# GRU with group norms and a four-direction selective scan

A Trainium2 kernel in raw Bass, and a series of changes to it. Each change is traced through the code, then its result is given.

The kernel runs a GRU over 196 tokens, adds its projected output to the input, applies a group norm, an input projection and a depthwise convolution, and spills `x1`, `z` and `xc` per image pair to DRAM. The last phase loops over 16 pairs, and each pair runs four scan directions of 12 groups, so a running group index `G` counts 48 per pair. For each group the Tensor engine spreads projected rows into PSUM, the Vector engine multiplies (`m1`), scans and multiplies again (`m3`), the Scalar engine supplies decays, and the Tensor engine reduces into banks 4 and 5. The normalisation, gating, output projection and residual of each pair but the last are interleaved into the early groups of the next pair. Each engine follows its own program, and only semaphore counts such as `bb_ready`, `m1_done`, `red_done` and `o_ready` order one engine against another.

## The inputs

The reference program's inputs, by name, type and shape:

~~~text
x: float32 [32, 14, 14, 384]
L0_conv_Wx: float32 [1152, 384]
L0_conv_bx: float32 [1152]
L0_conv_Wh: float32 [1152, 384]
L0_conv_bh: float32 [1152]
L0_conv_Wp: float32 [384, 384]
L1_conv_in_proj_w: float32 [384, 384]
L1_conv_conv_w: float32 [192, 1, 3, 3]
L1_conv_conv_b: float32 [192]
L1_conv_x_proj_w: float32 [4, 56, 192]
L1_conv_dt_projs_w: float32 [4, 192, 24]
L1_conv_dt_projs_b: float32 [4, 192]
L1_conv_A_logs: float32 [768, 16]
L1_conv_Ds: float32 [768]
L1_conv_out_norm_g: float32 [192]
L1_conv_out_norm_b: float32 [192]
L1_conv_out_proj_w: float32 [384, 192]
~~~

## The kernel

This version passes the check below. Parts that the changes do not touch are left out, as marked.

~~~python
from contextlib import ExitStack
import concourse.bass as bass
from concourse import mybir
F32 = mybir.dt.float32
BF16 = mybir.dt.bfloat16
ALU = mybir.AluOpType
ACT = mybir.ActivationFunctionType
B, H, W, C = 32, 14, 14, 384
T = H * W
KC = C // 128
NJ = 4
CJ = C // NJ
SEQ = KC * B
G3 = 3 * CJ
GN = 12
PAIRS = B // 2
DI = C // 2
N = 16
R = 24
K4 = 4
T2 = 2 * T
TC = 3 * T
GRP = 12
GC = 4 * T
RING = 3
EPS = 1e-5
A_LOG_MAX = 88.72
SMALL = 0.022
P_CW, P_CB, P_DTB, P_AL, P_DS, P_G, P_B = 0, 9, 10, 14, 78, 82, 83
NP = 84
def build(nc, x_seq, x_pair, wx, wh, bx, bh, wp, win, par, xproj, dtproj, wout, out):
    x1_dram = nc.dram_tensor("x1_dram", [PAIRS, 128, KC * T2], F32)
    z_dram = nc.dram_tensor("z_dram", [PAIRS, 128, TC], F32)
    xc_dram = nc.dram_tensor("xc_dram", [PAIRS + 1, 128, TC], F32)
    with ExitStack() as ctx:
        def sb(name, shape, dt=F32):
            return ctx.enter_context(nc.sbuf_tensor(name, shape, dt))
        def sem(name):
            return ctx.enter_context(nc.semaphore(name))
# ... lines 40 to 88 left out
        ps = ctx.enter_context(nc.psum_tensor("ps", [128, 8, 512], F32))
# ... lines 90 to 92 left out
        def carve(cols, shape=None):
            a = arena[:, used[0]:used[0] + cols]
            used[0] += cols
            return a
# ... lines 97 to 133 left out
        convs = ((pad01, conv01_out, 2 * H + 1, par01, s["conv01_step"]), (pad2, conv2_out, H, par2, s["conv2_step"]))
        def conv_taps(eng, i, taps):
            for tap in taps:
                for pad, conv, rows, table, step in convs:
                    win_ = pad[:, tap // 3:tap // 3 + rows, tap % 3:tap % 3 + W]
                    dst = conv[:, 0:rows, :]
                    wv = table[:, P_CW + tap:P_CW + tap + 1]
                    if tap == 0:
                        ins = eng.tensor_scalar(dst, win_, wv, table[:, P_CB:P_CB + 1], ALU.mult, ALU.add)
                    else:
                        eng.wait_ge(step, i * 9 + tap)
                        ins = eng.scalar_tensor_tensor(dst, win_, wv, dst, ALU.mult, ALU.add)
                    ins.then_inc(step, 1)
        def two_images(rows):
            return rows.rearrange("p (b r) w -> p b r w", b=2)[:, :, 0:H, :]
# ... lines 149 to 156 left out
        def ring_of(k, g):
            return (k * GRP + g) % RING, da[k // 2][(k % 2 * GRP + g) % RING]
        block = ctx.enter_context(nc.Block())
        NWL = 22
        HALF = T // 2
        @block.sync
        def _(sp):
# ... lines 164 to 189 left out
            def spill_b(i):
                sp.wait_ge(s["z_ready"], i * 2 + 2)
                sp.dma_start(dram(z_dram, i), z_out[:, :]).then_inc(s["z_spilled"], 16)
                sp.wait_ge(s["xc_ready"], i * 2 + 2)
                sp.dma_start(dram(xc_dram, i), xc_out[:, :]).then_inc(s["xc_spilled"], 16)
            def spill_a(i):
                sp.wait_ge(s["x1_ready"], i + 1)
                sp.wait_ge(s["x1_spilled"], i * 16)
                sp.dma_start(dram(x1_dram, i), flat(x1)).then_inc(s["x1_spilled"], 16)
            sp.wait_ge(s["x1_ready"], 1)
            sp.dma_start(dram(x1_dram, 0), flat(x1)).then_inc(s["x1_spilled"], 16)
            with sp.Fori(1, PAIRS) as i:
                sp.wait_ge(s["xin_ready"], i * 16)
                sp.dma_start(flat(x_in), dram(x_pair, i)).then_inc(s["xin_ready"], 16)
# ... lines 204 to 212 left out
            sp.dma_start(xc, dram(xc_dram, 0)).then_inc(s["xc_loaded"], 16)
            def fin_loads(i):
                sp.dma_start(xc_fin, dram(xc_dram, i)).then_inc(s["fin_x"], 16)
                sp.dma_start(z_fin, dram(z_dram, i)).then_inc(s["fin_z"], 16)
                sp.dma_start(flat(x1), dram(x1_dram, i)).then_inc(s["fin_x1"], 16)
            def next_x(i):
                sp.wait_ge(s["du_ready"], i * 4 + 4)
                sp.dma_start(xc, dram(xc_dram, i + 1)).then_inc(s["xc_loaded"], 16)
            def store(i):
                sp.wait_ge(s["o_ready"], i * 3 + 3)
                sp.dma_start(dram(out, i), o_sb.rearrange("p a b -> p (a b)")).then_inc(s["out_stored"], 16)
            fin_loads(0)
            next_x(0)
            with sp.Fori(1, PAIRS) as i:
                store(i - 1)
                sp.wait_ge(s["out_stored"], i * 16)
                sp.wait_ge(s["fin_x"], i * 16)
                sp.wait_ge(s["fin_z"], i * 16)
                sp.wait_ge(s["fin_x1"], i * 16)
                fin_loads(i)
                next_x(i)
            store(PAIRS - 1)
            sp.wait_ge(s["out_stored"], 16 * PAIRS)
        @block.gpsimd
        def _(pool):
            pool.memset(dt_w[:, :, :, :], 0.0).then_inc(s["staging_clear"], 1)
            pool.memset(x_in[:, :, :], 0.0).then_inc(s["staging_clear"], 1)
            pool.memset(xhat[:, :, :], 0.0).then_inc(s["staging_clear"], 1)
            pool.memset(ident[:, :], 0.0).then_inc(s["ident0"], 1)
            pool.wait_ge(s["ident0"], 1)
            pool.affine_select(out=ident[:, :], in_=ident[:, :], compare_op=ALU.not_equal, fill=1.0, base=0,
# ... lines 244 to 271 left out
            def norm(t, p, first=False):
                if not first:
                    pool.wait_ge(s["x_ready"], t + 0)
                pool.tensor_tensor(x_tmp[:, :], tok(t), gmean[:, :], ALU.subtract).then_inc(s["xs_tmp"], 1)
                pool.wait_ge(s["xs_tmp"], t + 1)
                if not first:
                    pool.wait_ge(s["xpart_done"], t - 1)
                pool.tensor_tensor(x_cur[:, p, :], x_tmp[:, :], grstd[:, :], ALU.mult).then_inc(s["x_ready"], 1)
            def tok(t):
                return arena[:, bass.ds(t * SEQ, SEQ)] if not isinstance(t, int) else arena[:, t * SEQ:(t + 1) * SEQ]
            def keep(t, p):
                pool.wait_ge(s["h_ready"], t + 2)
                pool.tensor_copy(tok(t), h_t[:, p, :]).then_inc(s["hist_done"], 1)
# ... lines 285 to 293 left out
            def rstd_c(i):
                pool.wait_ge(s["gn_step"], i * 8 + 7)
                pool.tensor_tensor(grstd[:, 0:6], gsum[:, 0:6], neg_half[:, 0:6], ALU.pow).then_inc(s["rstd_ready"], 1)
# ... lines 297 to 300 left out
            def small_parts(st, b):
                pool.wait_ge(s["xdbl_ready"], 2 * st + 2)
                pool.tensor_tensor(resid[0:96, :], xdbl[0:96, :], bcs[b][0:96, :], ALU.subtract).then_inc(s["resid_ready"], 1)
                pool.wait_ge(s["mid_ready"], 2 * st + 2)
                pool.tensor_tensor(bcs[b][64:96, :], resid[64:96, :], midt[64:96, :], ALU.subtract).then_inc(s["parts_ready"], 1)
            def deltas(st, k, b, first=False):
                pool.wait_ge(s["parts_ready"], st + 1)
                pool.wait_ge(s["soft_step"], 3 * st + 3)
                pool.tensor_tensor(poly, poly, soft, ALU.mult).then_inc(s["series_step"], 1)
# ... lines 310 to 318 left out
                if not first:
                    pool.wait_ge(s["da_ready"], (st - 1) * GRP)
                pool.tensor_tensor(delta[b], lnp, relu, ALU.add).then_inc(s["delta_ready"], 1)
                pool.wait_ge(s["delta_ready"], st + 1)
                if not first:
                    pool.wait_ge(s["m1_done"], (st - 1) * GRP)
                pool.tensor_tensor(du[b], delta[b], xt if k % 2 else xc, ALU.mult).then_inc(s["du_ready"], 1)
            pool.wait_ge(s["xc_loaded"], 16)
            small_parts(0, 0)
            deltas(0, 0, 0, True)
            def pair(i):
                for k in range(K4):
                    st = i * K4 + (k + 1)
                    small_parts(st, (k + 1) % 2)
                    deltas(st, (k + 1) % K4, (k + 1) % 2)
# ... lines 334 to 337 left out
        def _(dve):
# ... lines 339 to 341 left out
            dve.memset(bc_w[:, :, :, :, :], 0.0).then_inc(s["bcw_step"], 1)
            dve.memset(avg[:, :, :], 0.0).then_inc(s["avg_ready"], 1)
            dve.wait_ge(s["avg_ready"], 1)
            dve.memset(avg[:, 0, :], 1.0 / DI).then_inc(s["avg_ready"], 1)
            dve.memset(avg[0:64, 1, :], 1.0 / DI).then_inc(s["avg_ready"], 1)
            dve.memset(avg[64:128, 2, :], 1.0 / DI).then_inc(s["avg_ready"], 1)
            dve.memset(avg[0:64, 3, 0:64], 1.0 / DI).then_inc(s["avg_ready"], 1)
            dve.memset(avg[64:128, 3, 64:128], 1.0 / DI).then_inc(s["avg_ready"], 1)
            dve.memset(wout2[64:128, 0, :], 0.0).then_inc(s["avg_ready"], 1)
            dve.memset(wout2[0:64, 1, :], 0.0).then_inc(s["avg_ready"], 1)
            dve.memset(avg[:, 4, 0:64], 1.0 / DI).then_inc(s["avg_ready"], 1)
            dve.memset(avg[:, 5, 64:128], 1.0 / DI).then_inc(s["avg_ready"], 1)
            dve.wait_ge(s["wload"], 16 * NWL)
            dve.wait_ge(s["bcw_step"], 1)
# ... lines 356 to 386 left out
            for src, dst, bias in ((par01, a01, abias01), (par2, a2, abias2)):
                src = src[:, P_AL:P_AL + K4 * N]
                dve.tensor_scalar(dst[:, :], src, A_LOG_MAX, None, ALU.min).then_inc(s["a_capped"], 1)
                dve.tensor_scalar(bias[:, :], src, A_LOG_MAX, -1e30, ALU.is_gt, ALU.mult).then_inc(s["a_capped"], 1)
            dve.tensor_reduce(dsum01[:, :], par01[:, P_DS:P_DS + K4], mybir.AxisListType.X, ALU.add).then_inc(s["avg_ready"], 1)
            dve.tensor_reduce(dsum2[:, :], par2[:, P_DS:P_DS + K4], mybir.AxisListType.X, ALU.add).then_inc(s["avg_ready"], 1)
            dve.wait_ge(s["a_exp"], 2)
            dve.tensor_scalar(a01[:, :], a01[:, :], -1.0, None, ALU.mult).then_inc(s["a_capped"], 1)
            dve.tensor_scalar(a2[:, :], a2[:, :], -1.0, None, ALU.mult).then_inc(s["a_capped"], 1)
            dve.wait_ge(s["a_capped"], 6)
            for dst, bias in ((a01, abias01), (a2, abias2)):
                dve.scalar_tensor_tensor(dst[:, :], bias[:, :], 0.0, dst[:, :], ALU.is_equal, ALU.mult).then_inc(s["avg_ready"], 1)
            for h in range(2):
                dve.wait_ge(s[f"xload{h}"], 16)
                with dve.Fori(0, SEQ) as c:
                    v = seq[:, h * HALF:(h + 1) * HALF, bass.ds(c, 1)].rearrange("p t c -> p (t c)")
                    dve.bn_stats(stats[:, bass.ds(c, 1), 2 * h:2 * h + 2, :].rearrange("p c a b -> p (c a b)"), v
# ... lines 404 to 412 left out
            dve.tensor_tensor(dev[:, :, :], dev[:, :, :], dev[:, :, :], ALU.mult).then_inc(s["a_gn"], 1)
            dve.wait_ge(s["a_gn"], 4)
            dve.scalar_tensor_tensor(dev[:, :, :], dev[:, :, :], float(T // 4), stats[:, :, :, 2], ALU.mult, ALU.add
                                     ).then_inc(s["a_gn"], 1)
            dve.wait_ge(s["a_gn"], 5)
            dve.tensor_reduce(gsum[:, :], dev[:, :, :], mybir.AxisListType.X, ALU.add).then_inc(s["a_gn"], 1)
            dve.wait_ge(s["a_g2"], 1)
            dve.tensor_scalar(gsum[:, :], ps[:, 3, 0:SEQ], 1.0 / T, EPS, ALU.mult, ALU.add).then_inc(s["a_gn"], 1)
            def step(t, p, first=False):
                dve.wait_ge(s["sig_ready"], t + 1)
                dve.tensor_tensor(rh[:, :], rz[:, 0:CJ], ps[:, p, G3:4 * CJ], ALU.mult).then_inc(s["rh_ready"], 1)
                dve.wait_ge(s["rh_ready"], t + 1)
                dve.tensor_tensor(cand_pre[:, :], rh[:, :], ps[:, p, 0:CJ], ALU.add).then_inc(s["pre_ready"], 1)
                dve.tensor_tensor(zh[:, :], rz[:, CJ:2 * CJ], h_nat[:, :], ALU.mult).then_inc(s["zh_ready"], 1)
                dve.tensor_scalar(omz[:, :], rz[:, CJ:2 * CJ], -1.0, 1.0, ALU.mult, ALU.add).then_inc(s["omz_ready"], 1)
                dve.wait_ge(s["omz_ready"], t + 1)
                dve.wait_ge(s["tanh_ready"], t + 1)
                dve.tensor_tensor(blend[:, :], omz[:, :], cand[:, :], ALU.mult).then_inc(s["blend_ready"], 1)
                dve.wait_ge(s["blend_ready"], t + 1)
                dve.wait_ge(s["zh_ready"], t + 1)
                dve.tensor_tensor(h_nat[:, :], blend[:, :], zh[:, :], ALU.add).then_inc(s["hnat_ready"], 1)
                dve.wait_ge(s["hnat_ready"], t + 1)
                if not first:
                    dve.wait_ge(s["hist_done"], t - 1)
                dve.transpose(h_t[:, p, :], h_nat[:, :]).then_inc(s["h_ready"], 1)
            dve.wait_ge(s["const_ready"], 2)
            step(0, 0, True)
            step(1, 1, True)
            with dve.Fori(1, T // 2) as i:
                for p in range(2):
                    step(i * 2 + p, p)
            st6 = stats[:, 0:KC * 2, 0:2, :]
            mean2 = st6[:, :, :, 1]
            dv = dev[:, 0:6, 0:2]
            def add_and_stats(i, first=False):
                dve.wait_ge(s["yproj_ready"], i + 1)
                dve.wait_ge(s["xin_ready"], i * 16 + 16)
                if not first:
                    dve.wait_ge(s["x1_spilled"], i * 16)
                    dve.wait_ge(s["xhat_ready"], i * 6)
                dve.tensor_tensor(x1[:, :, :], x_in[:, :, :], ps[:, 0:3, 0:T2], ALU.add).then_inc(s["x1_ready"], 1)
                dve.wait_ge(s["x1_ready"], i + 1)
                for kc in range(KC):
                    for b in range(2):
                        dve.bn_stats(st6[:, 2 * kc + b, :, :].rearrange("p a b -> p (a b)"),
                                     x1[:, kc, b * T:(b + 1) * T]).then_inc(s["stats_ready"], 1)
                dve.wait_ge(s["stats_ready"], i * 6 + 6)
                dve.tensor_tensor(gsum[:, 0:6], mean2[:, :, 0], mean2[:, :, 1], ALU.add).then_inc(s["gn_step"], 1)
            def deviations(i):
                dve.wait_ge(s["g1_ready"], i + 1)
                dve.tensor_scalar(gmean[:, 0:6], ps[:, 6, 0:6], 0.5, None, ALU.mult).then_inc(s["gn_step"], 1)
                dve.wait_ge(s["gn_step"], i * 8 + 2)
                dve.tensor_tensor(dv, mean2, gmean[:, 0:6].unsqueeze(2).broadcast_to([128, 6, 2]), ALU.subtract
                                  ).then_inc(s["gn_step"], 1)
                dve.wait_ge(s["gn_step"], i * 8 + 3)
                dve.tensor_tensor(dv, dv, dv, ALU.mult).then_inc(s["gn_step"], 1)
                dve.wait_ge(s["gn_step"], i * 8 + 4)
                dve.scalar_tensor_tensor(dv, dv, float(T // 2), st6[:, :, :, 2], ALU.mult, ALU.add).then_inc(s["gn_step"], 1)
                dve.wait_ge(s["gn_step"], i * 8 + 5)
                dve.tensor_tensor(gsum[:, 0:6], dv[:, :, 0], dv[:, :, 1], ALU.add).then_inc(s["gn_step"], 1)
            def variance(i):
                dve.wait_ge(s["g2_ready"], i + 1)
                dve.tensor_scalar(gsum[:, 0:6], ps[:, 7, 0:6], 1.0 / T, EPS, ALU.mult, ALU.add).then_inc(s["gn_step"], 1)
            def normalise(i, first=False):
                dve.wait_ge(s["rstd_ready"], i + 1)
                dve.scalar_tensor_tensor(gmean[:, 0:6], gmean[:, 0:6], -1.0, grstd[:, 0:6], ALU.mult, ALU.mult
                                         ).then_inc(s["gn_step"], 1)
                dve.wait_ge(s["gn_step"], i * 8 + 8)
                if not first:
                    dve.wait_ge(s["inproj_ready"], i + 0)
                for c in range(6):
                    v = (slice(None), c // 2, slice(c % 2 * T, c % 2 * T + T))
                    dve.tensor_scalar(xhat[v], x1[v], grstd[:, c:c + 1], gmean[:, c:c + 1], ALU.mult, ALU.add
                                      ).then_inc(s["xhat_ready"], 1)
            def convolve(i, taps, first=False):
                if taps[0] == 0:
                    dve.wait_ge(s["pad_ready"], i * 2 + 2)
                    if not first:
                        dve.wait_ge(s["xc_ready"], i * 2)
                conv_taps(dve, i, taps)
            add_and_stats(0, True)
            deviations(0)
            variance(0)
            normalise(0, True)
            def norm_and_convolve(i, first=False):
                add_and_stats(i)
                convolve(i - 1, range(0, 4), first)
                deviations(i)
                convolve(i - 1, range(4, 7))
                variance(i)
                convolve(i - 1, range(7, 9))
                normalise(i)
            norm_and_convolve(1, True)
            with dve.Fori(2, PAIRS) as i:
                norm_and_convolve(i)
            convolve(PAIRS - 1, range(9))
            dve.wait_ge(s["inproj_ready"], PAIRS)
            for q in range(RING):
                for d in range(2):
                    z0 = da[d][q].rearrange("p (r t) -> p r t", t=T)
                    dve.memset(z0[:, :, 0:1] if d == 0 else z0[:, :, T - 1:T], 0.0).then_inc(s["d_zero"], 1)
            dve.wait_ge(s["d_zero"], 2 * RING)
            def m1(i, k, g, G, b, first=False):
                dux, bank, view = group_aps(g)
                q, _ = ring_of(k, g)
                if g == 0:
                    dve.wait_ge(s["du_ready"], i * K4 + (k + 1))
                dve.wait_ge(s["bb_ready"], G + 1)
                if not first:
                    dve.wait_ge(s["red_done"], G - (RING - 1))
                dve.tensor_tensor(view(hb[q]), dux(du[b]), bank(0), ALU.mult).then_inc(s["m1_done"], 1)
            def scan(k, g, G):
                q, dec = ring_of(k, g)
                dve.wait_ge(s["m1_done"], G + 1)
                dve.wait_ge(s["da_ready"], G + 1)
                st = hb[q]
                if k < 2:
                    dve.tensor_tensor_scan(st, dec, st, 0.0, ALU.mult, ALU.add).then_inc(s["scan_done"], 1)
                else:
                    dve.tensor_tensor_scan(st[:, ::-1], dec[:, ::-1], st[:, ::-1], 0.0, ALU.mult, ALU.add
                                           ).then_inc(s["scan_done"], 1)
            def m3(k, g, G):
                _, bank, view = group_aps(g)
                q, _ = ring_of(k, g)
                dve.wait_ge(s["scan_done"], G + 1)
                dve.wait_ge(s["cb_ready"], G + 1)
                dve.tensor_tensor(view(hb[q]), view(hb[q]), bank(2), ALU.mult).then_inc(s["m3_done"], 1)
            def drain(i):
                dve.wait_ge(s["red_done"], (i + 1) * (K4 * GRP))
                dve.wait_ge(s["fin_x"], i * 16 + 16)
                dve.scalar_tensor_tensor(ysb[:, 0:T2], xc_fin[:, 0:T2], dsum01[:, 0:1], ps[:, 4, 0:T2], ALU.mult, ALU.add
                                         ).then_inc(s["y_drained"], 1)
                dve.scalar_tensor_tensor(ysb[:, T2:TC], xc_fin[:, T2:TC], dsum2[:, 0:1], ps[:, 5, 0:T], ALU.mult, ALU.add
                                         ).then_inc(s["y_drained"], 1)
            def centre(i):
                dve.wait_ge(s["mean_ready"], i + 1)
                dve.tensor_tensor(yc[:, 0:T2], ysb[:, 0:T2], ps[:, 6, 0:T2], ALU.subtract).then_inc(s["yc_ready"], 1)
                dve.tensor_tensor(yc[:, T2:TC], ysb[:, T2:TC], ps[:, 7, 0:T], ALU.subtract).then_inc(s["yc_ready"], 1)
            def gate(i):
                dve.wait_ge(s["rstd2_step"], i * 3 + 3)
                dve.wait_ge(s["fin_z"], i * 16 + 16)
                for lo, hi, table in ((0, T2, par01), (T2, TC, par2)):
                    dve.scalar_tensor_tensor(yc[:, lo:hi], yc[:, lo:hi], table[:, P_G:P_G + 1], ysq[:, lo:hi],
                                             ALU.mult, ALU.mult).then_inc(s["norm_step"], 1)
                dve.wait_ge(s["norm_step"], i * 2 + 2)
                for lo, hi, table in ((0, T2, par01), (T2, TC, par2)):
                    dve.scalar_tensor_tensor(yc[:, lo:hi], yc[:, lo:hi], table[:, P_B:P_B + 1], z_fin[:, lo:hi],
                                             ALU.add, ALU.mult).then_inc(s["gated"], 1)
            def residual(i, oc):
                dve.wait_ge(s["oproj_ready"], i * 3 + (oc + 1))
                dve.wait_ge(s["fin_x1"], i * 16 + 16)
                dve.tensor_tensor(o_sb[:, oc, :], x1[:, oc, :], ps[:, 6 + oc % 2, 0:T2], ALU.add).then_inc(s["o_ready"], 1)
            def choose(st):
                dve.wait_ge(s["series_step"], 4 * st + 4)
                dve.scalar_tensor_tensor(poly, soft, SMALL, poly, ALU.is_lt, ALU.mult).then_inc(s["choice_ready"], 1)
            def pair(i, head):
                for k in range(K4):
                    for g in range(GRP):
                        G = i * (K4 * GRP) + (k * GRP + g)
                        scan(k, g, G)
                        k2, g2 = (k, g + 1) if g + 1 < GRP else (k + 1, 0)
                        if k2 < K4:
                            m1(i, k2, g2, G + 1, k2 % 2, head and k2 * GRP + g2 < RING)
                        else:
                            m1_next(i, G + 1)
                        m3(k, g, G)
                        if g == (10 if k == 0 else 7):
                            choose(i * K4 + (k + 1))
                        if not head:
                            if (k, g) == (0, 0):
                                drain(i - 1)
                            if (k, g) == (0, 2):
                                centre(i - 1)
                            if (k, g) == (0, 5):
                                gate(i - 1)
                            if (k, g) == (0, 10):
                                residual(i - 1, 0)
                            if (k, g) == (0, 11):
                                residual(i - 1, 1)
                            if (k, g) == (1, 1):
                                residual(i - 1, 2)
            def m1_next(i, G):
                dux, bank, view = group_aps(0)
                dve.wait_ge(s["du_ready"], i * K4 + (K4 + 1))
                dve.wait_ge(s["bb_ready"], G + 1)
                dve.wait_ge(s["red_done"], G - (RING - 1))
                dve.tensor_tensor(view(hb[0]), dux(du[0]), bank(0), ALU.mult).then_inc(s["m1_done"], 1)
            choose(0)
            m1(0, 0, 0, 0, 0, True)
            pair(0, True)
            with dve.Fori(1, PAIRS) as i:
                pair(i, False)
            drain(PAIRS - 1)
            centre(PAIRS - 1)
            gate(PAIRS - 1)
            for oc in range(KC):
                residual(PAIRS - 1, oc)
        @block.scalar
        def _(act):
# ... lines 612 to 615 left out
            def step(t, p):
                act.wait_ge(s["gates_ready"], t + 1)
                act.activation(rz[:, :], ps[:, p, CJ:G3], ACT.Sigmoid).then_inc(s["sig_ready"], 1)
                act.wait_ge(s["pre_ready"], t + 1)
                act.activation(cand[:, :], cand_pre[:, :], ACT.Tanh).then_inc(s["tanh_ready"], 1)
            with act.Fori(0, T // 2) as i:
                for p in range(2):
                    step(i * 2 + p, p)
# ... lines 624 to 637 left out
            def conv_silu(i, first=False):
                if not first:
                    act.wait_ge(s["xc_spilled"], i * 16)
                act.wait_ge(s["conv2_step"], i * 9 + 9)
                act.activation(xc_out[:, T2:TC], conv2_out[:, :, :].rearrange("p h w -> p (h w)"), ACT.Silu).then_inc(s["xc_ready"], 1)
                act.wait_ge(s["conv01_step"], i * 9 + 9)
                act.activation(xc_out[:, 0:T2].rearrange("p (b h w) -> p b h w", b=2, h=H), two_images(conv01_out[:, :, :]), ACT.Silu).then_inc(s["xc_ready"], 1)
            act.wait_ge(s["pad_zero"], 2)
            act.preload_act_table_set("silu_and_others")
# ... lines 647 to 653 left out
            def turn(i):
                act.wait_ge(s["xc_loaded"], i * 16 + 16)
                act.activation(xt.rearrange("p (r w h) -> p r h w", r=3, w=W),
                               xc.rearrange("p (r h w) -> p r h w", r=3, h=H), ACT.Copy).then_inc(s["xt_ready"], 1)
            def read_bc(st, b, first=False):
                act.wait_ge(s["bc_ready"], st + 1)
                if not first:
                    act.wait_ge(s["dt_ready"], st + 0)
                    act.wait_ge(s["parts_ready"], st + 0)
                    act.wait_ge(s["cb_ready"], (st - 1) * GRP)
                act.activation(xdbl[:, :], ps[:, 6, 0:T2], ACT.Copy).then_inc(s["xdbl_ready"], 1)
                act.activation(bcs[b][0:96, :], ps[0:96, 6, 0:T2], ACT.Copy).then_inc(s["xdbl_ready"], 1)
            def mid_parts(st, b):
                act.wait_ge(s["resid_ready"], st + 1)
                act.activation(bcs[b][32:64, :], resid[32:64, :], ACT.Copy).then_inc(s["mid_ready"], 1)
                act.activation(midt[64:96, :], resid[64:96, :], ACT.Copy).then_inc(s["mid_ready"], 1)
            def softplus(st, k, first=False):
                act.wait_ge(s["dt_ready"], st + 1)
                if not first:
                    act.wait_ge(s["delta_ready"], st + 0)
                for lo, hi, bank, table in ((0, T2, 7, par01), (T2, TC, 6, par2)):
                    bias = table[:, P_DTB + k:P_DTB + k + 1]
                    act.activation(soft[:, lo:hi], ps[:, bank, 0:hi - lo], ACT.Abs, bias=bias).then_inc(s["dt_read"], 1)
                    act.activation(relu[:, lo:hi], ps[:, bank, 0:hi - lo], ACT.Relu, bias=bias).then_inc(s["dt_read"], 1)
                act.wait_ge(s["dt_read"], 4 * st + 4)
                act.activation(soft, soft, ACT.Exp, scale=-1.0).then_inc(s["soft_step"], 1)
                act.wait_ge(s["soft_step"], 3 * st + 1)
                act.activation(lnp, soft, ACT.Ln, bias=1.0).then_inc(s["soft_step"], 1)
                act.activation(poly, soft, ACT.Copy, scale=1.0 / 3.0, bias=-0.5).then_inc(s["soft_step"], 1)
            def decays(i, k, g, G, b, first=False):
                _, dec = ring_of(k, g)
                r = dec.rearrange("p (r t) -> p r t", t=T)
                lo = 1 if k < 2 else 0
                if g == 0:
                    act.wait_ge(s["delta_ready"], i * K4 + (k + 1))
                if not first:
                    act.wait_ge(s["scan_done"], G - (RING - 1))
                if g < 8:
                    src = delta[b][:, 0:T2].rearrange("p (r t) -> p r t", r=2)[:, :, lo:lo + T - 1]
                    for m in range(2):
                        n = 2 * g + m
                        ins = act.activation(r[:, 2 * m:2 * m + 2, lo:lo + T - 1], src, ACT.Exp,
                                             scale=a01[:, k * N + n:k * N + n + 1], bias=abias01[:, k * N + n:k * N + n + 1])
                else:
                    for m in range(4):
                        n = 4 * (g - 8) + m
# ... lines 700 to 702 left out
            def square(i):
                act.wait_ge(s["yc_ready"], i * 2 + 2)
                act.activation(ysq, yc, ACT.Square).then_inc(s["ysq_ready"], 1)
            def rstd(i):
                act.wait_ge(s["var_ready"], i + 1)
                act.activation(ysq[:, 0:T2], ps[:, 6, 0:T2], ACT.Ln, bias=EPS
                               ).then_inc(s["rstd2_step"], 1)
                act.activation(ysq[:, T2:TC], ps[:, 7, 0:T], ACT.Ln, bias=EPS).then_inc(s["rstd2_step"], 1)
                act.wait_ge(s["rstd2_step"], i * 3 + 2)
                act.activation(ysq, ysq, ACT.Exp, scale=-0.5).then_inc(s["rstd2_step"], 1)
            def pair(i, head):
                for k in range(K4):
                    st = i * K4 + (k + 1)
                    kn, b = (k + 1) % K4, (k + 1) % 2
                    slots = (5, 6, 8) if k == 0 else (3, 4, 5)
                    for g in range(GRP):
                        decays(i, k, g, i * (K4 * GRP) + (k * GRP + g), k % 2, head and k * GRP + g < RING)
                        if k == 0 and not head:
                            if g == 4:
                                square(i - 1)
                            if g == 5:
                                rstd(i - 1)
                        if g == slots[0]:
                            read_bc(st, b)
                        if g == slots[1]:
                            mid_parts(st, b)
                        if g == slots[2]:
                            softplus(st, kn)
                        if k == 3 and g == 9:
                            turn(i + 1)
            turn(0)
            read_bc(0, 0, True)
            mid_parts(0, 0)
            softplus(0, 0, True)
            act.wait_ge(s["avg_ready"], 14)
            act.wait_ge(s["d_zero"], 2 * RING)
            pair(0, True)
            with act.Fori(1, PAIRS) as i:
                pair(i, False)
            square(PAIRS - 1)
            rstd(PAIRS - 1)
        @block.tensor
        def _(pe):
            def group_average(src, bank, cols, done):
                for oc in range(KC):
                    ks = [k for k in range(KC) if abs(k - oc) < 2]
                    for k in ks:
                        mm = pe.matmul(ps[:, bank, oc * cols:(oc + 1) * cols], gavg[:, k, oc * 128:(oc + 1) * 128],
                                       src[:, k * cols:(k + 1) * cols], start=(k == ks[0]), stop=(k == ks[-1]))
                mm.then_inc(done, 1)
# ... lines 753 to 766 left out
            def h_part(p):
                for k in range(KC):
                    for j in range(NJ):
                        mm = pe.matmul(ps[32 * j:32 * j + 32, p, CJ:4 * CJ], h_t[:, 1 - p, 32 * k:32 * k + 32],
                                       wh_sb[:, k, j, :], start=False, stop=(k == KC - 1))
                mm.then_inc(s["gates_ready"], 1)
# ... lines 773 to 777 left out
            def step(t, p, last=False):
                pe.wait_ge(s["h_ready"], t + 1)
                h_part(p)
                if not last:
                    pe.wait_ge(s["x_ready"], t + 2)
                    x_part(1 - p)
            with pe.Fori(0, T // 2 - 1) as i:
                for p in range(2):
                    step(i * 2 + p, p)
            step(T - 2, 0)
            step(T - 1, 1, True)
            def y_proj(i, first=False):
                if not first:
                    pe.wait_ge(s["x1_ready"], i + 0)
                for oc in range(KC):
                    for k in range(KC):
                        col = i * 2 + k * 32
                        rhs = seq[:, :, col:col + 2] if isinstance(i, int) else seq[:, :, bass.ds(col, 2)]
                        mm = pe.matmul(ps[:, oc, 0:T2].rearrange("p (b t) -> p b t", b=2), wp_sb[:, k, oc * 128:(oc + 1) * 128],
                                       rhs.rearrange("p t b -> p b t"), start=(k == 0), stop=(k == KC - 1))
                mm.then_inc(s["yproj_ready"], 1)
# ... lines 799 to 812 left out
            def norm_sums(i):
                pe.wait_ge(s["gn_step"], i * 8 + 1)
                group_average(gsum, 6, 2, s["g1_ready"])
                pe.wait_ge(s["gn_step"], i * 8 + 6)
                group_average(gsum, 7, 2, s["g2_ready"])
# ... lines 818 to 828 left out
            def bc_proj(i, k, st, first=False):
                x = xt if k % 2 else xc
                pe.wait_ge(s["xc_loaded"], i * 16 + 16)
                if k % 2:
                    pe.wait_ge(s["xt_ready"], i + 1)
                if not first:
                    pe.wait_ge(s["dt_read"], 4 * st)
                for bc in range(2):
                    for tile in range(3):
                        mm = pe.matmul(ps[:, 6, bc * T:(bc + 1) * T], bc_w[:, k, bc, tile, :], x[:, tile * T:(tile + 1) * T],
                                       start=(tile == 0), stop=(tile == 2))
                mm.then_inc(s["bc_ready"], 1)
            def dt_proj(k, st):
                pe.wait_ge(s["xdbl_ready"], 2 * st + 2)
                pe.matmul(ps[:, 7, 0:T2], dt_w[:, k, 0, :], xdbl[:, :], start=True, stop=True)
                pe.matmul(ps[:, 6, 0:T], dt_w[:, k, 1, :], xdbl[:, 0:T], start=True, stop=False)
                pe.matmul(ps[:, 6, 0:T], dt_w[:, k, 2, :], xdbl[:, T:T2], start=False, stop=True).then_inc(s["dt_ready"], 1)
            def spread(g, part, bank, b, done):
                rhs = bcs[b][0:96, part * T:(part + 1) * T]
                for m in range(4):
                    n, kind = (2 * g + m // 2, m % 2) if g < 8 else (4 * (g - 8) + m, 2)
                    mm = pe.matmul(ps[:, bank + m // 2, m % 2 * T:m % 2 * T + T], sel[:, n, kind, :], rhs, start=True, stop=True)
                mm.then_inc(done, 1)
            def reduce(k, g, G, start, stop):
                q, _ = ring_of(k, g)
                runs = 2 if g < 8 else 4
                pe.wait_ge(s["m3_done"], G + 1)
                for m in range(runs):
                    cols = GC // runs
                    bank = 4 if g < 8 else 5
                    src = hb[q][:, m * cols:(m + 1) * cols]
                    dst = ps[:, bank, 0:cols]
                    if k % 2:
                        src = src.rearrange("p (r w h) -> p r h w", w=W, h=H)
                        dst = dst.rearrange("p (r h w) -> p r h w", h=H, w=W)
                    mm = pe.matmul(dst, ident[:, :], src, start=(start and m == 0), stop=(stop and m == runs - 1))
                mm.then_inc(s["red_done"], 1)
            def first_of_pair(k, g):
                return k == 0 and g in (0, 8)
            def last_of_pair(k, g):
                return k == K4 - 1 and g in (7, GRP - 1)
            def averages(i, src, done):
                pe.matmul(ps[:, 6, 0:T2], avg[:, 0, :], src[:, 0:T2], start=True, stop=False)
# ... lines 872 to 876 left out
            def mean(i):
                pe.wait_ge(s["y_drained"], i * 2 + 2)
                pe.wait_ge(s["dt_read"], (i + 1) * 16 + 4)
                averages(i, ysb, s["mean_ready"])
            def var(i):
                pe.wait_ge(s["ysq_ready"], i + 1)
                averages(i, ysq, s["var_ready"])
            def out_proj(i, oc):
                bank = 6 + oc % 2
                pe.wait_ge(s["gated"], i * 2 + 2)
                if oc == 2:
                    pe.wait_ge(s["o_ready"], i * 3 + 1)
                c = slice(oc * 128, (oc + 1) * 128)
                pe.matmul(ps[:, bank, 0:T2], wout01[:, c], yc[:, 0:T2], start=True, stop=False)
                for b in range(2):
                    mm = pe.matmul(ps[:, bank, b * T:(b + 1) * T], wout2[:, b, c],
                                   yc[:, T2:TC], start=False, stop=(b == 1))
                mm.then_inc(s["oproj_ready"], 1)
            def pair(i, head):
                for k in range(K4):
                    st = i * K4 + (k + 1)
                    inext, kn = (i, k + 1) if k + 1 < K4 else (i + 1, 0)
                    s1, s2 = (4, 6) if k == 0 else (2, 3)
                    for g in range(GRP):
                        G = i * (K4 * GRP) + (k * GRP + g)
                        if g == 0:
                            pe.wait_ge(s["parts_ready"], st)
                        if not (head and k == 0 and g == 0):
                            pe.wait_ge(s["m1_done"], G + 0)
                        spread(g, 0, 0, k % 2, s["bb_ready"])
                        if not (head and k == 0 and g == 0):
                            pe.wait_ge(s["m3_done"], G + 0)
                        spread(g, 1, 2, k % 2, s["cb_ready"])
                        if (k, g) != (0, 0):
                            kp, gp = (k, g - 1) if g else (k - 1, GRP - 1)
                            if (kp, gp) == (0, 0) and not head:
                                pe.wait_ge(s["y_drained"], i * 2)
                            reduce(kp, gp, G - 1, first_of_pair(kp, gp), last_of_pair(kp, gp))
                        elif not head:
                            reduce(K4 - 1, GRP - 1, G - 1, False, True)
                        if k == 0 and not head:
                            if g == 1:
                                mean(i - 1)
                            if g == 3:
                                var(i - 1)
                            if g >= 9:
                                if g == 9:
                                    pe.wait_ge(s["dt_read"], 4 * st + 4)
                                out_proj(i - 1, g - 9)
                        if g == s1:
                            if k == 0 and not head:
                                pe.wait_ge(s["rstd2_step"], i * 3)
                            if k == 1 and not head:
                                pe.wait_ge(s["o_ready"], i * 3)
                            bc_proj(inext, kn, st)
                        if g == s2:
                            dt_proj(kn, st)
            pe.wait_ge(s["bcw_step"], 13)
            pe.wait_ge(s["sel_step"], 13)
            pe.wait_ge(s["ident_ready"], 1)
            pe.wait_ge(s["z_ready"], 2 * PAIRS)
            pe.wait_ge(s["pad_ready"], 2 * PAIRS)
            pe.wait_ge(s["gn_step"], 8 * PAIRS)
            pe.wait_ge(s["avg_ready"], 14)
            bc_proj(0, 0, 0, True)
            dt_proj(0, 0)
            pair(0, True)
            with pe.Fori(1, PAIRS) as i:
                pair(i, False)
            pe.wait_ge(s["parts_ready"], PAIRS * K4 + 1)
            pe.wait_ge(s["m1_done"], PAIRS * K4 * GRP)
            spread(0, 0, 0, 0, s["bb_ready"])
            reduce(K4 - 1, GRP - 1, PAIRS * K4 * GRP - 1, False, True)
            mean(PAIRS - 1)
            var(PAIRS - 1)
            for oc in range(KC):
                if oc == 0:
                    pe.wait_ge(s["rstd2_step"], 3 * PAIRS)
                out_proj(PAIRS - 1, oc)
def dram(t, i):
    return t[i] if isinstance(i, int) else t[bass.ds(i, 1), :, :].rearrange("o p c -> (o p) c")
def flat(t):
    return t[:, :, :].rearrange("p a b -> p (a b)")
def kernel(**inputs):
    import numpy as np
    import concourse.bacc as bacc
    from concourse.bass_utils import run_bass_kernel_spmd as run
    a = {k: np.asarray(v) for k, v in inputs.items()}
    x = a["x"]
# ... lines 966 to 985 left out
    for name, v in lay.items():
        v = np.ascontiguousarray(v)
        arrays[name] = v
        args.append(nc.dram_tensor(name, v.shape, mybir.dt.from_np(v.dtype), kind="ExternalInput").ap())
    args.append(nc.dram_tensor("out_0", (PAIRS, 128, KC * T2), F32, kind="ExternalOutput").ap())
# ... lines 991 to 995 left out
~~~

## The check

Each version is built for the chip and then run in the instruction-level simulator with its race detector on. The run must end, and the outputs must be finite and agree with the reference within bounds. A version can fail by a data race (a PSUM bank conflict among them), a semaphore race, a deadlock, NaN or inf, wrong values, a read of memory that it has not written, or a refusal by the build. The simulator fills memory that was never written with NaN and refuses most reads of bytes that still belong to an earlier tile.

## Change 1, to the kernel above

~~~diff
--- before.py
+++ after.py
@@ -425,8 +425,8 @@
                 dve.tensor_tensor(cand_pre[:, :], rh[:, :], ps[:, p, 0:CJ], ALU.add).then_inc(s["pre_ready"], 1)
                 dve.tensor_tensor(zh[:, :], rz[:, CJ:2 * CJ], h_nat[:, :], ALU.mult).then_inc(s["zh_ready"], 1)
                 dve.tensor_scalar(omz[:, :], rz[:, CJ:2 * CJ], -1.0, 1.0, ALU.mult, ALU.add).then_inc(s["omz_ready"], 1)
+                dve.wait_ge(s["tanh_ready"], t + 1)
                 dve.wait_ge(s["omz_ready"], t + 1)
-                dve.wait_ge(s["tanh_ready"], t + 1)
                 dve.tensor_tensor(blend[:, :], omz[:, :], cand[:, :], ALU.mult).then_inc(s["blend_ready"], 1)
                 dve.wait_ge(s["blend_ready"], t + 1)
                 dve.wait_ge(s["zh_ready"], t + 1)
@@ -899,11 +899,10 @@
                     s1, s2 = (4, 6) if k == 0 else (2, 3)
                     for g in range(GRP):
                         G = i * (K4 * GRP) + (k * GRP + g)
-                        if g == 0:
-                            pe.wait_ge(s["parts_ready"], st)
-                        if not (head and k == 0 and g == 0):
-                            pe.wait_ge(s["m1_done"], G + 0)
-                        spread(g, 0, 0, k % 2, s["bb_ready"])
+                        if g == GRP - 1:
+                            pe.wait_ge(s["parts_ready"], st + 1)
+                        pe.wait_ge(s["m1_done"], G + 1)
+                        spread((g + 1) % GRP, 0, 0, (k if g < GRP - 1 else k + 1) % 2, s["bb_ready"])
                         if not (head and k == 0 and g == 0):
                             pe.wait_ge(s["m3_done"], G + 0)
                         spread(g, 1, 2, k % 2, s["cb_ready"])
@@ -940,6 +939,8 @@
             pe.wait_ge(s["avg_ready"], 14)
             bc_proj(0, 0, 0, True)
             dt_proj(0, 0)
+            pe.wait_ge(s["parts_ready"], 1)
+            spread(0, 0, 0, 0, s["bb_ready"])
             pair(0, True)
             with pe.Fori(1, PAIRS) as i:
                 pair(i, False)
~~~

The change swaps two Vector waits in the GRU `step`, issues each `spread` into banks 0-1 one group earlier, adds one such `spread` before the first `pair`, and keeps the one after the last. Two things are to be checked: whether every `spread` into banks 0-1, the trailing one included, starts only after the `m1` reading those banks has finished, and whether each `m1_done` wait at `G + 1` can be met.

A `spread` at bank 0 writes `ps[:, bank + m // 2, ...]` for four values of `m`, so banks 0 and 1, and `m1` reads them through `bank(0)`. Inside the loop, group `G` waits for `m1_done` at `G + 1`, which covers multiplies 0 to `G`, before it writes for group `G + 1`. The last group is 15 * 48 + 47 = 767, and its `spread` raises `bb_ready` to 769. That releases `m1_next` with `G` = 768, the 769th multiply.

The kept block then waits for `m1_done` at `PAIRS * K4 * GRP` = 768 and `parts_ready` at 65, both already waited for in group 767. The `m3_done` waits between stop at 767, and `m3` for group 766 precedes `m1_next` on the Vector engine. The trailing write is unordered against that read, and an overlap of the two is what the Trainium skill's page "PSUM — Partial Sum Buffer" calls a bank collision.

`m1` for `G` needs `bb_ready` from the previous group and, past the first three groups, `red_done` at `G - 2`, raised in group `G - 2`. Each `G + 1` wait is met, so the trailing block is reached.

Verdict: it fails with a data race.

Result: the version failed with a data race.

~~~text
PsumBankConflict: PSUM bank conflict (core 0): PE WRITE(ps) and the earlier DVE READ(ps) both use PSUM bank 0, partitions 0-31, and nothing orders them: the earlier instruction is DVE instruction #4784 and engine PE is only synchronized with DVE instructions through #4782. Two engines may not access one 2048-byte PSUM bank within the same 32-partition quadrant at the same time, reads included and whether or not their bytes overlap (here partitions 0-127 on DVE and 0-127 on PE): the bank is one single-ported RAM per partition and the hardware does not arbitrate. On trn2 the NEFF runs to completion and NRT reports TRAINIUM_NC_ERROR_TYPE_PSUM_COLLISION (NRT_EXEC_COMPLETED_WITH_ERR, code 1004), a colliding read can return corrupted data and a colliding Activation or DVE write is mostly dropped; measured for every pairing of a PE write, an Activation read or write and a DVE read or write in one block, clean across quadrants and across banks. Order the two with a semaphore wait, or put them on different banks. (neuron-cc's scheduler fences such pairs, in a pass concourse does not run; Tile serializes the accesses to each PSUM bank.)
[cut]
~~~

## Change 2, to the kernel above

~~~diff
--- before.py
+++ after.py
@@ -484,27 +484,23 @@
                     v = (slice(None), c // 2, slice(c % 2 * T, c % 2 * T + T))
                     dve.tensor_scalar(xhat[v], x1[v], grstd[:, c:c + 1], gmean[:, c:c + 1], ALU.mult, ALU.add
                                       ).then_inc(s["xhat_ready"], 1)
-            def convolve(i, taps, first=False):
+            def convolve(i, taps):
                 if taps[0] == 0:
                     dve.wait_ge(s["pad_ready"], i * 2 + 2)
-                    if not first:
-                        dve.wait_ge(s["xc_ready"], i * 2)
+                    dve.wait_ge(s["xc_ready"], i * 2)
                 conv_taps(dve, i, taps)
             add_and_stats(0, True)
             deviations(0)
             variance(0)
             normalise(0, True)
-            def norm_and_convolve(i, first=False):
+            with dve.Fori(1, PAIRS) as i:
                 add_and_stats(i)
-                convolve(i - 1, range(0, 4), first)
+                convolve(i - 1, range(0, 4))
                 deviations(i)
                 convolve(i - 1, range(4, 7))
                 variance(i)
                 convolve(i - 1, range(7, 9))
                 normalise(i)
-            norm_and_convolve(1, True)
-            with dve.Fori(2, PAIRS) as i:
-                norm_and_convolve(i)
             convolve(PAIRS - 1, range(9))
             dve.wait_ge(s["inproj_ready"], PAIRS)
             for q in range(RING):
@@ -561,6 +557,8 @@
             def residual(i, oc):
                 dve.wait_ge(s["oproj_ready"], i * 3 + (oc + 1))
                 dve.wait_ge(s["fin_x1"], i * 16 + 16)
+                if oc == 0:
+                    dve.wait_ge(s["out_stored"], i * 16)
                 dve.tensor_tensor(o_sb[:, oc, :], x1[:, oc, :], ps[:, 6 + oc % 2, 0:T2], ALU.add).then_inc(s["o_ready"], 1)
             def choose(st):
                 dve.wait_ge(s["series_step"], 4 * st + 4)
~~~

The change folds the peeled first `norm_and_convolve` into one Vector loop from 1, with the `xc_ready` wait now unconditional, and adds an `out_stored` wait to `residual` at `oc == 0`. Two things are to be checked: whether the first pass of `convolve` can meet its `xc_ready` wait, and whether `store` for the previous pair can always complete without needing the `residual` that waits on `out_stored`.

In the first pass `i` is 1, so `convolve(i - 1, range(0, 4))` waits for `xc_ready` at 0 * 2 = 0, which any count meets. In pass `i` the wait is 2 * (i - 1), and each `conv_silu` adds two. The last one needed, `conv_silu(i - 2)`, waits for 9 * (i - 1) of `conv01_step` and `conv2_step`. The nine taps of `convolve(i - 2, ...)` raised those in the previous pass, so no later tap is needed.

`residual(i, 0)` waits for `out_stored` at 16 * i, which is stores 0 to `i - 1`. `store(i - 1)` waits for `o_ready` at 3 * i, raised by `residual(i - 1, 0)` to `residual(i - 1, 2)`. The last of these stands at direction 1, group 1 of `pair(i)`, while `residual(i, 0)` stands at direction 0, group 10 of `pair(i + 1)`, or after the loop for pair 15. Sync reaches that store after `next_x(i - 1)`, whose `du_ready` count 4 * i was already waited for by `m1` in `pair(i - 1)`. The store therefore never needs the blocked `residual`. Pair 0 waits for 0, and pair 15 for 240, fifteen stores of 16.

Verdict: it passes the check.

Result: the version passed the check.

## Change 3, on top of change 2

~~~diff
--- before.py
+++ after.py
@@ -225,7 +225,6 @@
             next_x(0)
             with sp.Fori(1, PAIRS) as i:
                 store(i - 1)
-                sp.wait_ge(s["out_stored"], i * 16)
                 sp.wait_ge(s["fin_x"], i * 16)
                 sp.wait_ge(s["fin_z"], i * 16)
                 sp.wait_ge(s["fin_x1"], i * 16)
@@ -935,7 +934,7 @@
             pe.wait_ge(s["z_ready"], 2 * PAIRS)
             pe.wait_ge(s["pad_ready"], 2 * PAIRS)
             pe.wait_ge(s["gn_step"], 8 * PAIRS)
-            pe.wait_ge(s["avg_ready"], 14)
+            pe.wait_ge(s["avg_ready"], 12)
             bc_proj(0, 0, 0, True)
             dt_proj(0, 0)
             pair(0, True)
~~~

The change deletes the Sync engine's `out_stored` wait inside its last loop and lowers the Tensor engine's `avg_ready` wait from 14 to 12. Two things are to be checked: whether `residual` rewrites `o_sb` only after the earlier `store` has read it, and whether the first 12 increments of `avg_ready` cover every tensor that the Tensor engine needs from that setup.

In the version it starts from, `residual(i, 0)` waits for `out_stored` at `i * 16` before it writes `o_sb`, and the writes for `oc` 1 and 2 follow it on the Vector engine. `store(i)` waits for `o_ready` at 3 * i + 3, which `residual(i, 2)` raises after that wait. Two stores are never in flight together, so 16 * i means that stores 0 to `i - 1` have landed. `fin_loads(i)` still follows the wait for `o_ready` at 3 * i inside `store(i - 1)`, so `residual(i - 1, oc)` has read `x1` by then.

The increments of `avg_ready` run in this order: eight memsets of `avg` and two of `wout2`, then `dsum01` and `dsum2`, then the final writes of `a01` and `a2`. The Tensor engine reads `avg` and `wout2` from this list, counts 1 to 10. The Trainium skill's page "PSUM — Partial Sum Buffer" states that the Vector queue is strict FIFO, so count 12 includes all ten. The preceding wait for `gn_step` at 128 ends in `normalise(15)`, far behind all fourteen in that queue.

Verdict: it passes the check.

Result: the version passed the check.

## Change 4, on top of change 2

~~~diff
--- before.py
+++ after.py
@@ -225,7 +225,6 @@
             next_x(0)
             with sp.Fori(1, PAIRS) as i:
                 store(i - 1)
-                sp.wait_ge(s["out_stored"], i * 16)
                 sp.wait_ge(s["fin_x"], i * 16)
                 sp.wait_ge(s["fin_z"], i * 16)
                 sp.wait_ge(s["fin_x1"], i * 16)
@@ -732,7 +731,7 @@
             read_bc(0, 0, True)
             mid_parts(0, 0)
             softplus(0, 0, True)
-            act.wait_ge(s["avg_ready"], 14)
+            act.wait_ge(s["avg_ready"], 12)
             act.wait_ge(s["d_zero"], 2 * RING)
             pair(0, True)
             with act.Fori(1, PAIRS) as i:
~~~

The change deletes the Sync engine's `out_stored` wait inside its last loop and lowers the Scalar engine's `avg_ready` wait from 14 to 12. Two things are to be checked: whether the final writes of `a01` and `a2` are ordered before `decays` reads them, and whether `residual` rewrites `o_sb` only after the earlier `store` has read it.

`avg_ready` receives ten increments from the `avg` and `wout2` memsets, two from `dsum01` and `dsum2`, and the 13th and 14th from the `scalar_tensor_tensor` that writes `a01` and `a2`. A Scalar wait for 12 does not include those two writes. Ahead of it, however, `softplus(0, 0, True)` waits for `dt_ready` at 1. The Tensor engine raises that count in `dt_proj(0, 0)`, which stands behind `pe.wait_ge(s["avg_ready"], 14)`. Count 14 needs both writes finished, and `pair(0, True)` with its `decays` follows `softplus` in the Scalar program. Both writes are therefore ordered before the first read.

In the version it starts from, `residual(i, 0)` waits for `out_stored` at `i * 16` before `o_sb` is written, and each store adds 16. `store(i)` is issued only after `o_ready` reaches 3 * i + 3, and `residual(i, 2)` raises that after the wait. At most one store is in flight, so 16 * i means that `store(i - 1)` has finished reading. That store waits for `o_ready` at 3 * i, from the residuals of earlier pairs, and Sync reaches it without a later residual, so the wait is always met.

Verdict: it passes the check.

Result: the version passed the check.

## Change 5, to the kernel above

~~~diff
--- before.py
+++ after.py
@@ -225,7 +225,6 @@
             next_x(0)
             with sp.Fori(1, PAIRS) as i:
                 store(i - 1)
-                sp.wait_ge(s["out_stored"], i * 16)
                 sp.wait_ge(s["fin_x"], i * 16)
                 sp.wait_ge(s["fin_z"], i * 16)
                 sp.wait_ge(s["fin_x1"], i * 16)
~~~

The change deletes the Sync engine's `out_stored` wait inside its last loop, between `store(i - 1)` and `fin_loads(i)`. Two things are to be checked: whether `residual` writes `o_sb` for a pair only after the previous pair's `store` has finished reading it, and whether `fin_loads(i)` overwrites `x1`, `xc_fin` and `z_fin` only after their readers for the previous pair have finished.

Sync issues `store(i - 1)` and then the three loads of `fin_loads(i)` on one queue. `residual(i, 0)` waits for `fin_x1` at `i * 16 + 16`, the full count of the `x1` load. The store and that load each move 128 rows, so each uses all 16 DMA engines. The Trainium skill's page "DMA: Bandwidth & Descriptors" states that within one queue of one engine, when a later descriptor completes, an earlier one has finished reading. With the load complete on all 16 engines, the store has read all of `o_sb`. The only remaining `out_stored` wait is for 16 * PAIRS = 256, the total of all 16 stores.

`fin_loads(i)` follows the wait for `o_ready` at 3 * i inside `store(i - 1)`. Each `residual(i - 1, oc)` raises `o_ready` after reading `x1`. It waits for `oproj_ready`, and `out_proj(i - 1, oc)` waits for `gated` at 2 * i, raised after `gate` reads `z_fin`. Earlier in the Tensor program `mean(i - 1)` waits for `y_drained` at 2 * i, raised after `drain` reads `xc_fin`. All three buffers are free when the loads start.

Verdict: it passes the check.

Result: the version passed the check.
